# A change to a kernel

A Trainium2 kernel in raw Bass. Each change is traced through the code before it is run; then its result is given, and at the end why.

## The inputs

From the reference program:

~~~python
kernel_name = 'mk_cond_seq_d2_seqx_r2_dd6e07'
~~~

The reference program's inputs, by name, type and shape:

~~~text
x: float32 [8, 1024, 512]
cond_2048: float32 [8, 1024]
mask_BxS_ff1: float32 [8, 1024]
L0_cond_norm_w: float32 [512]
L0_cond_norm_b: float32 [512]
L0_cond_q_w: float32 [512, 512]
L0_cond_q_b: float32 [512]
L0_cond_k_w: float32 [512, 512]
L0_cond_k_b: float32 [512]
L0_cond_v_w: float32 [512, 512]
L0_cond_v_b: float32 [512]
L0_cond_emb_w: float32 [1024, 1024]
L0_cond_emb_b: float32 [1024]
L0_cond_sb_norm_w: float32 [512]
L0_cond_sb_norm_b: float32 [512]
L0_cond_out_w: float32 [512, 512]
L0_cond_out_b: float32 [512]
L1_cond_ln_g: float32 [512]
L1_cond_ln_b: float32 [512]
L1_cond_ada_w: float32 [1536, 1024]
L1_cond_ada_b: float32 [1536]
L1_cond_in_proj_w: float32 [2048, 512]
L1_cond_conv_w: float32 [1024, 4]
L1_cond_conv_b: float32 [1024]
L1_cond_x_proj_w: float32 [96, 1024]
L1_cond_dt_proj_w: float32 [1024, 64]
L1_cond_dt_proj_b: float32 [1024]
L1_cond_A_log: float32 [1024, 16]
L1_cond_D_param: float32 [1024]
L1_cond_out_proj_w: float32 [512, 1024]
~~~

## The kernel

This version passes the check below. Parts that the changes do not touch are left out, as marked.

~~~python
import numpy as np
from contextlib import ExitStack
import concourse.bass as bass
from concourse import mybir
from concourse.alu_op_type import AluOpType as ALU
F32 = mybir.dt.float32
F32R = mybir.dt.float32r
ACT = mybir.ActivationFunctionType
P = 128
B, T, D = 8, 1024, 512
H, HD = 16, 32
TE = 1024
DI, NS, DTR, DC = 1024, 16, 64, 4
XD = DTR + 2 * NS
NT = T // P
KD = D // P
KE = TE // P
ND = DI // P
HG = P // HD
G = D // P
TB = T // 512
DG = 2
ZU = NT * 2
DL = ND // DG
EPS = 1e-5
BIG = 1e6
TILES = HG * NT
HALF = NT // 2
SR = 4
M_LAG, T_LAG, A_LAG = 1, 3, 4
C_LAG = A_LAG + HALF - 1
Y_LAG = C_LAG + 1
PT_BANKS = (4, 5, 7)
AV_KEYS = ((0, 1, 2), (3, 4, 5), (6, 7), ())
N0_STEP, QKV_STEP = 13, 17
N0_UNITS, QK_UNITS, V_UNITS = 2 * KD, 4 * G, NT
FRONT = N0_UNITS + QK_UNITS + V_UNITS
FIRST_V = N0_UNITS + QK_UNITS
STATS_AT, INV_AT, ROOT_AT, SHIFT_AT, NORM_AT = 5, 8, 10, 10, 12
STAGE = 4
def product_step(m):
    return QKV_STEP + m * 47 // 96
def unit_end(i):
    return N0_STEP + i // 2 if i < N0_UNITS else product_step(KD * (i - N0_UNITS) + KD - 1)
def copies_at(at, until=None):
    until = at + 1 if until is None else until
    found = []
    for i in range(FRONT):
        lag = 5 if i < N0_UNITS else 6
        if at <= unit_end(i) + lag < until:
            found.append((unit_end(i) + lag, i, 0))
        if N0_UNITS <= i < FIRST_V and at <= unit_end(i) + 7 < until:
            found.append((unit_end(i) + 7, i, 1))
    return sorted(found)
def stores_at(at, until=None):
    return [u for u in range(QK_UNITS) if at <= unit_end(N0_UNITS + u) + 7 < (at + 1 if until is None else until)]
def qk_of(u):
    return u // (2 * G), (u % (2 * G)) // 2, u % 2
def columns(i, n):
    return slice(i, i + n) if isinstance(i, int) else bass.ds(i, n)
PRO = 10
COLS = {}
# ... lines 63 to 67 left out
NPAR = _at
class Signal:
    def __init__(self, sem, per, first=0):
        self.sem, self.per, self.first = sem, per, first
    def at(self, b, n):
        return self.sem, b * self.per + (n + self.first)
def build(nc, x, condT, mask, params, q_w, k_w, v_w, v_b, emb_w, emb_b, out_w, out_b,
          adaT, ada_b, inT, xpT, dtT, D_row, opT, out):
    ctx = ExitStack()
    with ctx:
        def sb(name, shape):
            return ctx.enter_context(nc.sbuf_tensor(name, shape, F32))
        def sig(name, per, first=0):
            return Signal(ctx.enter_context(nc.semaphore(name)), per, first)
        b_rows = nc.dram_tensor("b_rows", (NS, T), F32).ap()
        gate_rows = nc.dram_tensor("gate_rows", (B, D), F32).ap()
        x1_keep = nc.dram_tensor("x1_keep", (P, NT * D), F32).ap()
        qk_keep = nc.dram_tensor("qk_keep", (4, D, T), F32).ap()
        z_keep = nc.dram_tensor("z_keep", (P, NT * DI), F32).ap()
# ... lines 87 to 96 left out
        X = area_acc[:, 0:NT * D].rearrange("p (n d) -> p n d", n=NT)
        XN = area_u[:, 0:NT * D].rearrange("p (n d) -> p n d", n=NT)
        V = XN
        Y = area_u[:, NT * D:2 * NT * D].rearrange("p (n d) -> p n d", n=NT)
# ... lines 101 to 104 left out
        q_stack = ctx.enter_context(nc.sbuf_tensor("q_stack", [P, 2, T], F32R))
        k_stack = ctx.enter_context(nc.sbuf_tensor("k_stack", [P, 2, T], F32R))
        hi_st = [q_stack[:, r // 2, (r % 2) * 512:(r % 2 + 1) * 512] for r in range(STAGE)]
        lo_st = [k_stack[:, r // 2, (r % 2) * 512:(r % 2 + 1) * 512] for r in range(STAGE)]
        neg_ident = ctx.enter_context(nc.sbuf_tensor("neg_ident", [P, P], F32R))
        part = [area_w2[:, r * 2 * T:(r + 1) * 2 * T].rearrange("p (m d) -> p m d", m=NT // 2) for r in range(2)]
        part.append(area_h[:, 0:2 * T].rearrange("p (m d) -> p m d", m=NT // 2))
        PT = area_h[:, :].rearrange("p (r m c) -> p r m c", r=2, m=NT)
        S = area_s[:, 0:SR * T].rearrange("p (r t) -> p r t", r=SR)
# ... lines 114 to 119 left out
        U = area_u[:, :].rearrange("p (n t) -> p n t", n=ND)
# ... lines 121 to 124 left out
        acc = area_acc[:, :].rearrange("p (n d) -> p n d", n=NT)
        acc_odd = area_acc[:, :].rearrange("p (m e d) -> p m e d", e=2, d=DI)[:, :, 1, :]
        XW = T + 8
        xin = area_h[:, 0:2 * XW].rearrange("p (r t) -> p r t", r=2)
# ... lines 129 to 138 left out
        def col(name, i, n=1):
            at = COLS[name][0]
            return par[:, at + i:at + i + n]
# ... lines 142 to 168 left out
        ps = ctx.enter_context(nc.psum_tensor("ps", [P, 8, 512], F32))
        def banks(i, n=TB):
            return ps[:, i:i + n, :].rearrange("p a c -> p (a c)")
# ... lines 172 to 198 left out
        s_bst = sig("b_rows_stored", 16)
        s_bb = [sig(f"b_row_broadcast{r}", 16 * DG * NS // 2) for r in range(2)]
        s_out = [sig(f"out_stored{r}", 16 * NT // 2, 1) for r in range(2)]
        class Norm:
            def __init__(self, n):
                self.stats = sig(f"{n}_stats", NT)
                self.mv = sig(f"{n}_mean_var", NT)
                self.eps = sig(f"{n}_var_eps", 2)
                self.inv = sig(f"{n}_inverse_var", 2)
                self.rstd = sig(f"{n}_rstd", 2)
                self.shift = sig(f"{n}_mean_rstd", 2)
                self.xhat = sig(f"{n}_xhat", NT)
                self.tp = sig(f"{n}_transposed", 2 * KD)
                self.ready = sig(f"{n}_ready", 2 * KD)
# ... lines 213 to 222 left out
        s_mx = sig("masked_and_max", G * TILES)
        s_ex = sig("exp_ready", G * TILES)
        s_pt = sig("probs_transposed", G * TILES * 2)
        s_pa = sig("probsT_copied_act", G * TILES)
        s_pv = sig("probsT_copied_dve", G * TILES)
        s_av = sig("av_ready", G * HG * 2)
        s_yc = sig("yT_copied", G * HG * 2)
        s_yt = sig("y_transposed", G * HG * 2)
        s_rd = sig("den_reciprocal", G * HG * 2)
        s_yn = sig("y_normalised", G * HG * 2)
        s_op = sig("attn_out_projected", NT)
        s_x1 = sig("x1_ready", NT)
        s_xz = sig("xin_pad_zeroed", 1)
        s_ip = sig("in_projected", ND)
        s_xe = sig("xin_copied", ND)
        s_c0 = sig("conv_last_tap", ND)
        s_cv = sig("conv_step", (DC - 1) * ND)
        s_u = sig("u_ready", ND)
        s_xd = sig("x_dbl_projected", 1)
        s_xde = sig("x_dbl_ready", 1)
        s_ct = sig("c_transposed", 1)
        s_cn = sig("c_ready", 1)
        s_ut = sig("u_transposed", NT)
        s_ai = sig("acc_started", NT)
        s_dp = sig("dt_projected", ND)
        s_dm = sig("dt_clamped", ND)
        s_de = sig("dt_exp", ND)
        s_dl = sig("dt_log", ND)
        s_dt = sig("dt_ready", ND)
        s_du = sig("dtu_ready", ND)
        UN = ND * NS
        s_dbu = sig("dbu_ready", UN, 4 * UN)
        s_da = sig("da_ready", UN, 6 * UN)
        s_h = sig("h_ready", UN, UN + 2)
        s_ht = sig("h_transposed", DG * NS * NT, 2 * UN + NT + 1)
        s_acc = sig("acc_added", UN, 6 * UN)
        s_ev = sig("c_times_h_ready", UN, 8 * UN)
        s_ad = sig("c_times_h_added", 16 * DG * NS)
        s_zp = sig("z_projected", ZU, 1)
        s_zc = sig("z_copied", ZU)
        s_zs = sig("z_stored", 16 * ZU, 1)
        s_zl = [sig(f"z_tile_loaded{r}", 16 * NT // 2) for r in range(2)]
        s_sz = sig("silu_z_ready", NT)
        s_yg = sig("gated", NT, 1)
        s_ygt = sig("gated_transposed", NT)
        s_yge = sig("gatedT_ready", NT)
        s_o = sig("ssm_out_projected", NT, 1)
        s_og = sig("out_gated", NT, 1)
        s_oa = sig("out_ready", NT)
        block = ctx.enter_context(nc.Block())
        @block.sync
        def _(sp):
            for r in range(2):
                sp.sem_inc(s_out[r].sem, s_out[r].first)
            sp.sem_inc(s_zs.sem, s_zs.first)
            sp.dma_start(par[:, :], params).then_inc(s_par.sem, 16)
            sp.dma_start(condc, condT.rearrange("(k p) b -> p k b", p=P)).then_inc(s_par.sem, 16)
            sp.dma_start(ebias[:, 0:2 * D], emb_b.partition_broadcast(B)).then_inc(s_par.sem, 16)
            sp.dma_start(ebias[:, 2 * D:5 * D], ada_b.partition_broadcast(B)).then_inc(s_par.sem, 16)
            sp.dma_start(wdt[0:DTR, :], dtT).then_inc(s_par.sem, 16)
            for k in range(KE):
                sp.dma_start(emb_st[:, k, :], emb_w[k * P:(k + 1) * P, :]).then_inc(s_emb.sem, 16)
                sp.dma_start(ada_st[k], adaT[k * P:(k + 1) * P, :]).then_inc(s_emb.sem, 16)
            sp.wait_ge(s_erb.sem, 1)
            sp.dma_start(gate_rows, erow[:, 4 * D:5 * D]).then_inc(s_gate.sem, 16)
            sp.wait_ge(s_gate.sem, 16)
            sp.wait_ge(s_pro.sem, PRO)
            def load_wq_wk():
                sp.dma_start(wq, q_w.rearrange("(k p) c -> p k c", p=P)).then_inc(s_wqk.sem, 16)
                sp.dma_start(wk, k_w.rearrange("(k p) c -> p k c", p=P)).then_inc(s_wqk.sem, 16)
            def load_wv(inst):
                sp.wait_ge(*s_fp.at(inst, N0_UNITS + QK_UNITS // 2))
                sp.dma_start(wv, v_w.rearrange("(k p) c -> p k c", p=P)).then_inc(s_wv.sem, 16)
            def load_wo(inst):
                sp.wait_ge(*s_fp.at(inst, FIRST_V))
                sp.dma_start(wo, out_w.rearrange("(k p) c -> p k c", p=P)).then_inc(s_wo.sem, 16)
            def store_parts(inst, u):
                w, g, th = qk_of(u)
                sp.wait_ge(*s_hi.at(inst, u + 1))
                sp.dma_start(qk_keep[2 * w, g * P:(g + 1) * P, th * 512:(th + 1) * 512], hi_st[u % STAGE].bitcast(F32)
                             ).then_inc(s_fst[u % STAGE].sem, 16)
                sp.wait_ge(*s_fe.at(inst, N0_UNITS + u + 1))
                sp.dma_start(qk_keep[2 * w + 1, g * P:(g + 1) * P, th * 512:(th + 1) * 512], lo_st[u % STAGE].bitcast(F32)
                             ).then_inc(s_fst[u % STAGE].sem, 16)
            def load_stack(head, slot):
                for w, stack, order in ((0, q_stack, (0, 0, 1, 1)), (1, k_stack, (0, 1, 0, 1))):
                    for c, part in enumerate(order):
                        sp.dma_start(stack[c * HD:(c + 1) * HD, slot, :].bitcast(F32),
                                     qk_keep[2 * w + part, columns(head * HD, HD), :]).then_inc(s_stk[slot].sem, 16)
            def parts_stored(inst):
                for r in range(STAGE):
                    sp.wait_ge(*s_fst[r].at(inst, 32 * QK_UNITS // STAGE))
                    sp.nop(nofuse=True)
            def first_stacks():
                for j in range(2):
                    load_stack(j, j)
# ... lines 319 to 326 left out
            with sp.Fori(0, B) as b:
                sp.wait_ge(*s_o.at(b, 0))
                sp.nop(nofuse=True)
                sp.dma_start(wx, inT[:, 0:DI].rearrange("(k p) c -> p k c", p=P)).then_inc(s_wx.sem, 16)
                with sp.Fori(0, G - 1) as g:
                    for j in range(HG):
                        sp.wait_ge(*s_sc.at(b, g * TILES + (j + 1) * NT))
                        load_stack(g * HG + j + 2, j % 2)
                for j in range(2):
                    sp.wait_ge(*s_sc.at(b, (G - 1) * TILES + (j + 1) * NT))
                    load_stack((G - 1) * HG + j + 2, j)
                sp.wait_ge(*s_av.at(b, G * HG * 2))
                sp.dma_start(wxp, xpT.rearrange("(k p) c -> p k c", p=P)).then_inc(s_xpd.sem, 16)
                sp.dma_start(D_bc, D_row.partition_broadcast(P)).then_inc(s_xpd.sem, 16)
                sp.wait_ge(*s_x1.at(b, NT))
                sp.dma_start(x1_keep, area_acc[:, 0:NT * D]).then_inc(s_x1s.sem, 16)
                sp.dma_start(wz, inT[:, DI:2 * DI].rearrange("(k p) c -> p k c", p=P)).then_inc(s_wz.sem, 16)
                sp.wait_ge(*s_xde.at(b, 1))
                sp.dma_start(b_rows, xdT[DTR:DTR + NS, :]).then_inc(s_bst.sem, 16)
                sp.wait_ge(*s_bst.at(b, 16))
                sp.nop(nofuse=True)
                with sp.Fori(0, NS // 2) as i:
                    for q in range(2):
                        sp.wait_ge(*s_dbu.at(b, i * (2 * DL) + DL * (q - 1)))
                        sp.dma_start(bb[:, q, :], b_rows[bass.ds(i * 2 + q, 1), :].rearrange("a t -> (a t)")
                                     .partition_broadcast(P)).then_inc(s_bb[q].sem, 16)
                for r in range(NS):
                    sp.wait_ge(*s_dbu.at(b, DL * (NS + r - 1)))
                    sp.dma_start(bb[:, r % 2, :], b_rows[r:r + 1, :].rearrange("a t -> (a t)")
                                 .partition_broadcast(P)).then_inc(s_bb[r % 2].sem, 16)
                    if r == 0:
                        sp.wait_ge(*s_zp.at(b, ZU))
                        load_wq_wk()
                    for u in stores_at(DL * r - 5, DL * r - 1):
                        store_parts(b + 1, u)
                        if u == QK_UNITS // 2 - 1:
                            load_wv(b + 1)
                        if u == QK_UNITS - 1:
                            load_wo(b + 1)
                            parts_stored(b + 1)
                first_stacks()
                for half in (1, 0):
                    sp.wait_ge(*s_ad.at(b, 16 * (DG * NS - 1 - half)))
                    sp.nop(nofuse=True)
                    sp.dma_start(wp[:, half * ND // 2:(half + 1) * ND // 2, :],
                                 opT[half * DI // 2:(half + 1) * DI // 2, :].rearrange("(k p) c -> p k c", p=P)
                                 ).then_inc(s_wp[half].sem, 16)
                def load_z(n):
                    sp.dma_start(sz[:, n % 2, :], z_keep[:, n * DI:(n + 1) * DI]).then_inc(s_zl[n % 2].sem, 16)
                def load_x1(n):
                    sp.dma_start(x1t[:, n % 2, :], x1_keep[:, n * D:(n + 1) * D]).then_inc(s_x1l[n % 2].sem, 16)
                sp.wait_ge(*s_zs.at(b, 16 * 4))
                sp.nop(nofuse=True)
                for n in range(2):
                    sp.wait_ge(*s_dbu.at(b, UN - DL * (1 - n)))
                    sp.nop(nofuse=True)
                    load_z(n)
                sp.wait_ge(*s_acc.at(b, UN))
                sp.nop(nofuse=True)
                sp.wait_ge(*s_ev.at(b, UN))
                sp.nop(nofuse=True)
                sp.wait_ge(*s_x1s.at(b, 16))
                sp.nop(nofuse=True)
                sp.wait_ge(*s_zs.at(b, 16 * ZU))
                sp.nop(nofuse=True)
                load_x1(0)
                load_x1(1)
                sp.dma_start(gate_bc, gate_rows[bass.ds(b, 1), :].rearrange("a t -> (a t)").partition_broadcast(P)
                             ).then_inc(s_gbc.sem, 16)
                sp.wait_ge(*s_yg.at(b, 1))
                load_z(2)
                for n in range(NT):
                    if n + 3 < NT:
                        sp.wait_ge(*s_yg.at(b, n + 2))
                        load_z(n + 3)
                    sp.wait_ge(*s_oa.at(b, n + 1))
                    sp.dma_start(out[bass.ds(b, 1), n * P:(n + 1) * P, :].rearrange("a p d -> (a p) d"),
                                 res[:, n % 2, :]).then_inc(s_out[n % 2].sem, 16)
                    if n + 2 < NT:
                        load_x1(n + 2)
# ... lines 407 to 409 left out
        def _(pool):
# ... lines 411 to 415 left out
            pool.memset(xdT[XD:P, :], 0.0).then_inc(s_ones.sem, 1)
            pool.wait_ge(s_ones.sem, 3)
            pool.affine_select(out=ident[:, :], in_=ident[:, :], compare_op=ALU.not_equal, fill=1.0, base=0,
                               pattern=[[-1, P]], channel_multiplier=1).then_inc(s_ones.sem, 1)
            pool.wait_ge(s_ones.sem, 4)
            pool.memset(ones_row, 1.0).then_inc(s_ones.sem, 1)
            pool.wait_ge(s_ones.sem, 5)
            pool.dma_start(wdt[96:97, 0:D], v_b.unsqueeze(0)).then_inc(s_vb.sem, 16)
            pool.wait_ge(s_pro.sem, PRO)
            def load_next(inst):
                at = inst if isinstance(inst, int) else inst & (B - 1)
                pool.dma_start(XN, x[columns(at, 1), :, :].rearrange("a (n p) d -> p (a n) d", p=P)).then_inc(s_xn.sem, 16)
            def load_residual(inst):
                at = inst if isinstance(inst, int) else inst & (B - 1)
                pool.dma_start(X, x[columns(at, 1), :, :].rearrange("a (n p) d -> p (a n) d", p=P)).then_inc(s_x.sem, 16)
                pool.dma_start(ob_bc, out_b.partition_broadcast(P)).then_inc(s_ob.sem, 16)
            def load_mask(inst):
                at = inst if isinstance(inst, int) else inst & (B - 1)
                pool.dma_start(mask_add, mask[columns(at, 1), :].rearrange("a t -> (a t)").partition_broadcast(P)
                               ).then_inc(s_mask.sem, 16)
            load_next(0)
            load_residual(0)
            pool.wait_ge(*n0.xhat.at(0, NT))
            load_mask(0)
            with pool.Fori(0, B) as b:
                pool.wait_ge(*s_x.at(b, 16))
                pool.wait_ge(*s_ob.at(b, 16))
                for n in range(NT):
                    pool.tensor_tensor(X[:, n, :], X[:, n, :], ob_bc[:, :], ALU.add).then_inc(s_xob.sem, 1)
                def inject(r, q, dl, k):
                    if isinstance(r, int) or q == 0:
                        pool.wait_ge(*s_du.at(b, k // (NS * DL) * DL + dl + 1))
                    if dl == 0:
                        pool.wait_ge(*s_bb[q].at(b, (r + (2 - q) if isinstance(r, int) else r * 2 + 2) * 8))
                    pool.wait_ge(*s_h.at(b, (k if isinstance(r, int) else r * (2 * DL) + k) - 1))
                    pool.tensor_tensor(dbu[:, dl % 2, :], U[:, k // (NS * DL) * DL + dl, :], bb[:, q, :], ALU.mult
                                       ).then_inc(s_dbu.sem, 1)
                def add_part(r, slot):
                    pool.wait_ge(*s_ev.at(b, (r + 1) * DL))
                    pool.nop(nofuse=True)
                    if not isinstance(r, int) or r:
                        pool.wait_ge(*s_ad.at(b, r * 16))
                        pool.nop(nofuse=True)
                    dg = r // NS if isinstance(r, int) else 0
                    pool.dma_start(acc_odd[:, :, dg * 512:(dg + 1) * 512], part[slot], accum_op=ALU.add
                                   ).then_inc(s_ad.sem, 16)
                for q in range(2):
                    for dl in range(DL):
                        inject(q, q, dl, q * DL + dl)
                with pool.Fori(1, NS // 2) as i:
                    for q in range(2):
                        for dl in range(DL):
                            inject(i, q, dl, q * DL + dl)
                            if dl == 1:
                                add_part(i * 2 + (q - 2), q)
                pool.wait_ge(*s_dbu.at(b, NS * DL))
                pool.nop(nofuse=True)
                load_next(b + 1)
                for r in range(NS):
                    for dl in range(DL):
                        at = r * DL + dl
                        inject(NS + r, r % 2, dl, NS * DL + at)
                        if dl == 1:
                            add_part(NS + r - 2, r % 2)
                for r in (2 * NS - 2, 2 * NS - 1):
                    add_part(r, 2 * (r % 2))
                pool.wait_ge(*s_da.at(b, UN))
                pool.nop(nofuse=True)
                load_mask(b + 1)
                pool.wait_ge(*s_ygt.at(b, NT))
                pool.nop(nofuse=True)
                load_residual(b + 1)
        @block.scalar
        def _(act):
            act.sem_inc(s_da.sem, s_da.first)
            act.sem_inc(s_ev.sem, s_ev.first)
            act.wait_ge(s_par.sem, 16 * 5)
            nc.scalar.activation(silu_c, condc, ACT.Silu).then_inc(s_silc.sem, 1)
            nc.scalar.activation(negA[:, :], col("alog", 0, ND * NS), ACT.Exp).then_inc(s_ea.sem, 1)
            def root(N, b):
                for hf in range(2):
                    rows = slice(hf * HALF, (hf + 1) * HALF)
                    act.wait_ge(*N.inv.at(b, hf + 1))
                    nc.scalar.activation(rstd[:, rows], rv[:, rows], ACT.Sqrt).then_inc(N.rstd.sem, 1)
            def affine(N, b, gains, shifts, func):
                for hf in range(2):
                    for k in range(KD):
                        act.wait_ge(*N.tp.at(b, hf * KD + k + 1))
                        act.nop(nofuse=True)
                        nc.scalar.activation(xT[:, k, hf * 512:(hf + 1) * 512], ps[:, hf * KD + k, :], func,
                                             scale=gains(k), bias=shifts(k)).then_inc(N.ready.sem, 1)
            def normalise_next(inst, n):
                act.wait_ge(*n0.shift.at(inst, n // HALF + 1))
                act.nop(nofuse=True)
                nc.scalar.activation(XN[:, n, :], XN[:, n, :], ACT.Identity, scale=rstd[:, n:n + 1], bias=nmr[:, n:n + 1]
                                     ).then_inc(n0.xhat.sem, 1)
            def copy_unit(inst, i, low):
                if not low:
                    act.wait_ge(*s_fp.at(inst, i + 1))
                    act.nop(nofuse=True)
                bank = 6 + i % 2
                if i < N0_UNITS:
                    hf, k = divmod(i, KD)
# ... lines 519 to 521 left out
                if i >= FIRST_V:
                    n = i - FIRST_V
                    at = 0 if isinstance(inst, int) else (inst & (B - 1)) * NT
                    nc.scalar.activation(V[:, n, :], ps[:, bank, :], ACT.Identity,
                                         scale=par[:, columns(at + (COLS["mask"][0] + n), 1)]).then_inc(s_fe.sem, 1)
# ... lines 527 to 548 left out
            with act.Fori(0, B) as b:
                nc.scalar.activation(warm[:, :], negA[:, 0:1], ACT.Exp).then_inc(s_warm.sem, 1)
                def attend_act(g, last):
                    for s in range(M_LAG, TILES + T_LAG):
# ... lines 553 to 558 left out
                        if t >= 0:
# ... lines 560 to 564 left out
                                elif half == 0:
                                    for r in range(2):
                                        act.wait_ge(*s_out[r].at(b, 0))
                            c = t % HALF
                            nc.scalar.activation(PT[:, (t // HALF) % 2, HALF:NT, c * P:(c + 1) * P],
                                                 ps[:, PT_BANKS[(2 * t + 1) % 3], :].rearrange("p (m c) -> p m c", m=HALF),
                                                 ACT.Copy).then_inc(s_pa.sem, 1)
                with act.Fori(0, G - 1) as g:
                    attend_act(g, False)
                attend_act(G - 1, True)
                root(n1, b)
                affine(n1, b, lambda k: gain0[:, bass.ds(b * KD + k, 1)], lambda k: shift0[:, bass.ds(b * KD + k, 1)],
                       ACT.Silu)
                root(n2, b)
                affine(n2, b, lambda k: gain1[:, bass.ds(b * KD + k, 1)], lambda k: shift1[:, bass.ds(b * KD + k, 1)],
                         ACT.Identity)
                act.wait_ge(*s_xz.at(b, 1))
                for n in range(ND + 1):
                    if n < ND:
                        act.wait_ge(*s_ip.at(b, n + 1))
                        if n >= 2:
                            act.wait_ge(*s_cv.at(b, (DC - 1) * (n - 1)))
                        nc.scalar.activation(xin[:, n % 2, DC - 1:DC - 1 + T], banks(2 * (n % 4)), ACT.Copy
                                             ).then_inc(s_xe.sem, 1)
                        if n >= 2:
                            act.wait_ge(*s_u.at(b, n - 1))
                        nc.scalar.activation(cv[:, n % 2, :], banks(2 * (n % 4)), ACT.Identity,
                                             scale=col("cw", n * DC + DC - 1), bias=col("cb", n)).then_inc(s_c0.sem, 1)
                    m = n - 1
                    if m >= 0:
                        act.wait_ge(*s_cv.at(b, (DC - 1) * (m + 1)))
                        nc.scalar.activation(U[:, m, :], cv[:, m % 2, :], ACT.Silu).then_inc(s_u.sem, 1)
                act.wait_ge(*s_xd.at(b, 1))
                nc.scalar.activation(xdT[0:XD, :], banks(0)[0:XD, :], ACT.Copy).then_inc(s_xde.sem, 1)
                for dg in range(DG):
                    def scale_by_c(r, n, slot):
                        rr = dg * NS + r
                        if n == 1 and (not isinstance(rr, int) or rr >= 2):
                            act.wait_ge(*s_ad.at(b, rr * 16 - 16))
                            act.nop(nofuse=True)
                        act.wait_ge(*s_ht.at(b, rr * NT + (n + 1)))
                        act.nop(nofuse=True)
                        nc.scalar.activation(part[slot][:, n // 2, :], ps[:, 5, :], ACT.Identity,
                                             scale=C_nat[:, n, columns(r, 1)]
                                             ).then_inc(s_ev.sem, 1)
                    def decay(r, tiles=range(DL), z_unit=None, z_bank=None, slot=None):
                        if slot is None:
                            slot = (r - 1) % 2
                        for dl in tiles:
                            k = (dg * NS + r) * DL + dl
                            if isinstance(r, int) and r == 0:
                                act.wait_ge(*s_dt.at(b, dg * DL + dl + 1))
                                act.nop(nofuse=True)
                            act.wait_ge(*s_h.at(b, k - 1))
                            act.nop(nofuse=True)
                            a_col = r + (dg * DL + dl) * NS
                            a_col = negA[:, a_col:a_col + 1] if isinstance(r, int) else negA[:, bass.ds(a_col, 1)]
                            nc.scalar.activation(banks(2 * (dl % 2)), dT[:, dl, :], ACT.Exp, scale=a_col
                                                 ).then_inc(s_da.sem, 1)
                            if dl and (not isinstance(r, int) or r):
                                scale_by_c(r - 1, 2 * dl - 1, slot)
                            if dl == 0 and (not isinstance(r, int) or r > 1):
                                scale_by_c(r - 2, NT - 1, 1 - slot)
                            if dl == 1 and z_unit is not None:
                                keep_z(z_unit, z_bank)
                            if dg and r * DL + dl == ROOT_AT:
                                root(n0, b + 1)
                            if dg and NORM_AT <= r * DL + dl < NORM_AT + NT:
                                normalise_next(b + 1, r * DL + dl - NORM_AT)
                            if dg:
                                for _, i, low in copies_at(r * DL + dl):
                                    copy_unit(b + 1, i, low)
                    def keep_z(k, bank):
                        act.wait_ge(*s_zp.at(b, k + 1))
                        act.nop(nofuse=True)
                        act.wait_ge(*s_zs.at(b, k * 16))
                        act.nop(nofuse=True)
                        nc.scalar.activation(z_st[:, :], ps[:, bank, :], ACT.Copy).then_inc(s_zc.sem, 1)
                        act.wait_ge(*s_zc.at(b, k + 1))
                        act.nop(nofuse=True)
                        act.dma_start(z_keep[:, columns(k * 512, 512)], z_st[:, :]).then_inc(s_zs.sem, 16)
# ... lines 646 to 656 left out
                    if dg == 0:
                        with act.Fori(0, NS // 2 - 1) as i:
                            decay(i * 2 + 2, z_unit=i * 2, z_bank=6, slot=1)
                            decay(i * 2 + 3, z_unit=i * 2 + 1, z_bank=7, slot=0)
                        scale_by_c(NS - 2, NT - 1, 0)
                        keep_z(ZU - 2, 6)
# ... lines 663 to 687 left out
        def _(dve):
# ... lines 689 to 693 left out
            dve.wait_ge(s_er.sem, 1)
            v.tensor_tensor(erow, ps[0:B, 0:5, :].rearrange("p a c -> p (a c)"), ebias, ALU.add).then_inc(s_erb.sem, 1)
            dve.wait_ge(s_ec.sem, 1)
            v.tensor_copy(ecol.rearrange("p s k b -> p (s k b)"), ps[:, 5, 0:4 * KD * B]).then_inc(s_pro.sem, 1)
            dve.wait_ge(s_pro.sem, 1)
            at = 1
            for scale_i, shift_i, w, bb_, gain, shift in ((0, 1, "sw", "sb", gain0, shift0), (3, 2, "lg", "lb", gain1, shift1)):
                def by_b(a):
                    return a[:, :].rearrange("p (b k) -> p k b", k=KD)
                def chan(name):
                    return col(name, 0, KD).unsqueeze(2).to_broadcast([P, KD, B])
# ... lines 705 to 708 left out
                dve.wait_ge(s_pro.sem, at + 3)
                v.tensor_tensor(by_b(shift), prod, ecol[:, shift_i], ALU.add).then_inc(s_pro.sem, 1)
                dve.wait_ge(s_pro.sem, at + 4)
                at += 4
# ... lines 713 to 716 left out
            def row_stats(N, src, n):
                v.bn_stats(stats[:, n, :], src[:, n, :]).then_inc(N.stats.sem, 1)
            def inverse_var(N, b, hf):
                rows = slice(hf * HALF, (hf + 1) * HALF)
                for n in range(hf * HALF, (hf + 1) * HALF):
                    dve.wait_ge(*N.stats.at(b, n + 1))
                    dve.nop(nofuse=True)
                    v.bn_aggr(mv[:, n, :], stats[:, n, :]).then_inc(N.mv.sem, 1)
                dve.wait_ge(*N.mv.at(b, (hf + 1) * HALF))
                v.tensor_scalar_add(rv[:, rows], mv[:, rows, 1], EPS).then_inc(N.eps.sem, 1)
                dve.wait_ge(*N.eps.at(b, hf + 1))
                v.reciprocal(rv[:, rows], rv[:, rows]).then_inc(N.inv.sem, 1)
            def normalise(N, b, src, hf):
                rows = slice(hf * HALF, (hf + 1) * HALF)
                dve.wait_ge(*N.rstd.at(b, hf + 1))
                v.scalar_tensor_tensor(out=nmr[:, rows], in0=mv[:, rows, 0], scalar=-1.0, in1=rstd[:, rows],
                                       op0=ALU.mult, op1=ALU.mult).then_inc(N.shift.sem, 1)
                dve.wait_ge(*N.shift.at(b, hf + 1))
                for n in range(hf * HALF, (hf + 1) * HALF):
                    v.tensor_scalar(xhat[:, n, :], src[:, n, :], rstd[:, n:n + 1], nmr[:, n:n + 1],
                                    ALU.mult, ALU.add).then_inc(N.xhat.sem, 1)
            def shift_next(inst, hf):
                rows = slice(hf * HALF, (hf + 1) * HALF)
                dve.wait_ge(*n0.rstd.at(inst, hf + 1))
                v.scalar_tensor_tensor(out=nmr[:, rows], in0=mv[:, rows, 0], scalar=-1.0, in1=rstd[:, rows],
                                       op0=ALU.mult, op1=ALU.mult).then_inc(n0.shift.sem, 1)
# ... lines 743 to 749 left out
            with dve.Fori(0, B) as b:
                dve.wait_ge(*s_mask.at(b, 16))
                v.tensor_scalar(mask_add, mask_add, -1.0, BIG, ALU.add, ALU.mult).then_inc(s_madd.sem, 1)
                dve.wait_ge(*s_madd.at(b, 1))
                dve.nop(nofuse=True)
                def attend_dve(g, last):
                    for s in range(M_LAG, TILES + Y_LAG):
                        t = s - M_LAG
                        if t < TILES:
# ... lines 759 to 762 left out
                            v.tensor_tensor_reduce(out=S[:, t % SR, :], in0=banks(2 * (t % 2)), in1=mask_add,
                                                   scale=-1.0, scalar=3.0e38, op0=ALU.add, op1=ALU.min,
                                                   accum_out=negmax[:, t:t + 1]).then_inc(s_mx.sem, 1)
                        t = s - Y_LAG
                        if t >= 0 and t % HALF == HALF - 1:
                            half = t // HALF
                            j, hf = half // 2, half % 2
# ... lines 770 to 776 left out
                        t = s - C_LAG
                        if 0 <= t < TILES and t % HALF == HALF - 1:
                            half = t // HALF
                            dve.wait_ge(*s_av.at(b, g * (2 * HG) + half + 1))
# ... lines 781 to 787 left out
                        if 0 <= t < TILES:
# ... lines 789 to 797 left out
                            v.tensor_copy(PT[:, (t // HALF) % 2, 0:HALF, c * P:(c + 1) * P],
                                          ps[:, PT_BANKS[2 * t % 3], :].rearrange("p (m c) -> p m c", m=HALF)
                                          ).then_inc(s_pv.sem, 1)
                        if last and s == TILES - HALF - 1 + Y_LAG + 1:
                            dve.wait_ge(*s_yn.at(b, G * HG * 2 - 1))
                            for n in range(HALF):
                                row_stats(n1, Y, n)
                            inverse_var(n1, b, 0)
                with dve.Fori(0, G - 1) as g:
                    attend_dve(g, False)
                attend_dve(G - 1, True)
# ... lines 809 to 814 left out
                for n in range(NT):
                    dve.wait_ge(*s_op.at(b, n + 1))
                    dve.wait_ge(*s_xob.at(b, n + 1))
                    v.tensor_tensor(X[:, n, :], ps[:, n, :], X[:, n, :], ALU.add).then_inc(s_x1.sem, 1)
                    dve.wait_ge(*s_x1.at(b, n + 1))
                    row_stats(n2, X, n)
# ... lines 821 to 827 left out
                for n in range(ND):
                    dve.wait_ge(*s_c0.at(b, n + 1))
                    for i in range(DC - 1):
                        if i:
                            dve.wait_ge(*s_cv.at(b, (DC - 1) * n + i))
                        v.scalar_tensor_tensor(out=cv[:, n % 2, :], in0=xin[:, n % 2, i:i + T],
                                               scalar=col("cw", n * DC + i), in1=cv[:, n % 2, :],
                                               op0=ALU.mult, op1=ALU.add).then_inc(s_cv.sem, 1)
                def clip(n):
                    dve.wait_ge(*s_dp.at(b, n + 1))
                    v.tensor_scalar(dtmp[:, n % DL, :], banks(2 * (n % DL)), col("dtb", n), 30.0,
                                    ALU.add, ALU.min).then_inc(s_dm.sem, 1)
                dve.wait_ge(*s_xpd.at(b, 32))
                dve.wait_ge(*s_x1s.at(b, 16))
# ... lines 842 to 852 left out
                dve.wait_ge(*s_cn.at(b, 1))
                for dg in range(DG):
                    clip(dg * DL + 2)
                    clip(dg * DL + 3)
                    def dt_and_dtu(dl):
                        n = dg * DL + dl
                        dve.wait_ge(*s_dl.at(b, n + 1))
                        v.scalar_tensor_tensor(out=dT[:, dl, :], in0=banks(2 * dl), scalar=col("dtb", n),
                                               in1=dtmp[:, dl, :], op0=ALU.add, op1=ALU.max).then_inc(s_dt.sem, 1)
                        dve.wait_ge(*s_dt.at(b, n + 1))
                        v.tensor_tensor(U[:, n, :], U[:, n, :], dT[:, dl, :], ALU.mult).then_inc(s_du.sem, 1)
                    def scan(r, q, dl):
                        k = (dg * NS + r) * DL + dl
                        dve.wait_ge(*s_da.at(b, k + 1))
                        dve.wait_ge(*s_dbu.at(b, k + 1))
                        if dl == 0:
                            dve.wait_ge(*s_ht.at(b, NT * (dg * NS + r - 1)))
                        v.tensor_tensor_scan(out=hs[:, q, dl, :], data0=banks(2 * (dl % 2)), data1=dbu[:, dl % 2, :],
                                             initial=0.0, op0=ALU.mult, op1=ALU.add).then_inc(s_h.sem, 1)
                    def add(r, n):
                        k = (dg * NS + r) * DL + n // 2
                        dve.wait_ge(*s_ht.at(b, (dg * NS + r) * NT + (n + 1)))
                        dve.wait_ge(*s_acc.at(b, k + 1 - DL))
                        part = acc[:, n, dg * 512:(dg + 1) * 512]
                        c_col = C_nat[:, n, r:r + 1] if isinstance(r, int) else C_nat[:, n, bass.ds(r, 1)]
                        v.scalar_tensor_tensor(out=part, in0=ps[:, 4, :], scalar=c_col, in1=part,
                                               op0=ALU.mult, op1=ALU.add).then_inc(s_acc.sem, 1)
                    def scan_and_add(r, q):
                        for dl in range(DL):
                            scan(r, q, dl)
                            add(r - 1, 2 * dl)
                            if dg:
                                at = r * DL + dl
                                if STATS_AT <= at < STATS_AT + HALF:
                                    if at == STATS_AT:
                                        dve.wait_ge(*s_xn.at(b + 1, 16))
                                    row_stats(n0, XN, 2 * (at - STATS_AT))
                                    row_stats(n0, XN, 2 * (at - STATS_AT) + 1)
                                if at == INV_AT:
                                    inverse_var(n0, b + 1, 0)
                                    inverse_var(n0, b + 1, 1)
                                if at == SHIFT_AT:
                                    shift_next(b + 1, 0)
                                    shift_next(b + 1, 1)
                    dt_and_dtu(0)
                    dt_and_dtu(1)
                    scan(0, 0, 0)
                    dt_and_dtu(2)
                    scan(0, 0, 1)
                    dt_and_dtu(3)
                    scan(0, 0, 2)
                    scan(0, 0, 3)
                    if dg == 0:
                        with dve.Fori(0, NS // 2 - 1) as i:
                            scan_and_add(i * 2 + 1, 1)
                            scan_and_add(i * 2 + 2, 0)
                        scan_and_add(NS - 1, 1)
                    else:
                        for r in range(1, NS):
                            scan_and_add(r, r % 2)
                    for n in range(0, NT, 2):
                        add(NS - 1, n)
                        if dg + 1 < DG and n in (4, 6):
                            clip((dg + 1) * DL + (n == 6))
                dve.wait_ge(*s_acc.at(b, UN))
                dve.wait_ge(*s_ad.at(b, 16 * DG * NS))
                dve.wait_ge(*s_gbc.at(b, 16))
                for s in range(NT + 2):
                    if s < NT:
                        dve.wait_ge(*s_sz.at(b, s + 1))
                        v.tensor_tensor(acc[:, s, :], acc[:, s, :], sz[:, s % 2, :], ALU.mult).then_inc(s_yg.sem, 1)
                    t = s - 2
                    if t >= 0:
                        dve.wait_ge(*s_o.at(b, t + 1))
                        if t >= 2:
                            dve.wait_ge(*s_out[t % 2].at(b, 16 * (t // 2)))
                        v.tensor_tensor(res[:, t % 2, :], ps[:, 6 + t % 2, :], gate_bc, ALU.mult
                                        ).then_inc(s_og.sem, 1)
                        dve.wait_ge(*s_og.at(b, t + 1))
                        dve.wait_ge(*s_x1l[t % 2].at(b, 16 * (t // 2 + 1)))
                        v.tensor_tensor(res[:, t % 2, :], res[:, t % 2, :], x1t[:, t % 2, :], ALU.add
                                        ).then_inc(s_oa.sem, 1)
        @block.tensor
        def _(pe):
            pe.sem_inc(s_ht.sem, s_ht.first)
            pe.sem_inc(s_zp.sem, s_zp.first)
            pe.sem_inc(s_o.sem, s_o.first)
            def mm(out, lhsT, rhs, k, last):
                return nc.tensor.matmul(out, lhsT, rhs, start=(k == 0), stop=(k == last))
            pe.wait_ge(s_silc.sem, 1)
            pe.wait_ge(s_emb.sem, 16 * 2 * KE)
            for k in range(KE):
                for c in range(2):
                    mm(ps[0:B, c, :], silu_c[:, k, :], emb_st[:, k, c * 512:(c + 1) * 512], k, KE - 1)
                for c in range(3):
                    last = mm(ps[0:B, 2 + c, :], silu_c[:, k, :], ada_st[k][:, c * 512:(c + 1) * 512], k, KE - 1)
            last.then_inc(s_er.sem, 1)
            pe.wait_ge(s_erb.sem, 1)
            pe.wait_ge(s_ones.sem, 4)
            for c in range(4 * KD):
                last = nc.tensor.transpose(ps[:, 5, c * B:(c + 1) * B], erow[:, c * P:(c + 1) * P], ident[0:B, 0:B])
            last.then_inc(s_ec.sem, 1)
            def norm_pe(N, b):
                for hf in range(2):
                    pe.wait_ge(*N.xhat.at(b, (hf + 1) * HALF))
                    for k in range(KD):
                        for c in range(HALF):
                            last = nc.tensor.transpose(ps[:, hf * KD + k, c * P:(c + 1) * P],
                                                       xhat[:, hf * HALF + c, k * P:(k + 1) * P], ident[:, :])
                        last.then_inc(N.tp.sem, 1)
            def n0_unit(inst, i):
                if i >= 2:
                    pe.wait_ge(*s_fe.at(inst, i - 1))
                hf, k = divmod(i, KD)
                pe.wait_ge(*n0.xhat.at(inst, (hf + 1) * HALF))
                for c in range(HALF):
                    last = nc.tensor.transpose(ps[:, 6 + i % 2, c * P:(c + 1) * P],
                                               XN[:, hf * HALF + c, k * P:(k + 1) * P], ident[:, :])
                last.then_inc(s_fp.sem, 1)
# ... lines 972 to 991 left out
            def front_step(inst, e):
                for i in range(N0_UNITS):
                    if N0_STEP + i // 2 == e:
                        n0_unit(inst, i)
                for u in range(QK_UNITS):
                    if unit_end(N0_UNITS + u) + 2 == e:
                        pe.wait_ge(*s_hi.at(inst, u + 1))
                        nc.tensor.matmul(ps[:, 6 + u % 2, :], neg_ident[:, :], hi_st[u % STAGE], start=False, stop=True,
                                         skip_group_check=True).then_inc(s_fs.sem, 1)
                for m in range(KD * (QK_UNITS + V_UNITS)):
                    if product_step(m) == e:
                        qkv_product(inst, m)
            pe.wait_ge(s_vb.sem, 16)
            pe.wait_ge(s_ni.sem, 1)
            for e in range(NS * DL):
                front_step(0, e)
            with pe.Fori(0, B) as b:
                def scores(g, s):
                    j, n = s // NT, s % NT
                    if n == 0:
                        pe.wait_ge(*s_stk[j % 2].at(b, g * 256 + 128 * (j // 2 + 1)))
                    if s >= 2 or not isinstance(g, int) or g:
                        pe.wait_ge(*s_mx.at(b, g * TILES + s - 1))
                    for th in range(TB):
                        done = mm(ps[:, 2 * (s % 2) + th, :], q_stack[:, j % 2, n * P:(n + 1) * P],
                                  k_stack[:, j % 2, th * 512:(th + 1) * 512], 0, 0)
                    done.then_inc(s_sc.sem, 1)
                def attend_pe(g, last_group):
                    for s in range(TILES + Y_LAG):
# ... lines 1021 to 1051 left out
                        t = s - C_LAG
                        if t >= 0 and t % HALF == HALF - 1:
                            half = t // HALF
                            pe.wait_ge(*s_yc.at(b, g * (2 * HG) + half + 1))
                            nc.tensor.transpose(ps[:, 6, P:2 * P], yT[:, half % 2, :], ident[:, :]
                                                ).then_inc(s_yt.sem, 1)
                        if not last_group and s >= Y_LAG + TILES - 2:
                            scores(g + 1, s - (Y_LAG + TILES - 2))
                scores(0, 0)
# ... lines 1061 to 1090 left out
                def project_dt(n):
                    for th in range(TB):
                        done = mm(ps[:, 2 * (n % DL) + th, :], wdt[0:DTR, n * P:(n + 1) * P],
                                  xdT[0:DTR, th * 512:(th + 1) * 512], 0, 0)
                    done.then_inc(s_dp.sem, 1)
# ... lines 1096 to 1112 left out
                pe.wait_ge(*s_ai.at(b, NT))
                for dg in range(DG):
                    if dg:
                        pe.wait_ge(*s_acc.at(b, dg * NS * DL))
                        pe.wait_ge(*s_ev.at(b, dg * NS * DL))
                        pe.wait_ge(*s_zc.at(b, ZU))
                    project_dt(dg * DL + 2)
# ... lines 1120 to 1123 left out
                    for r in range(dg * NS, (dg + 1) * NS):
                        pe.wait_ge(*s_h.at(b, (r + 1) * DL))
                        for n in range(NT):
                            pe.wait_ge(*(s_ev if n % 2 else s_acc).at(b, r * DL + n // 2))
                            for dl in range(DL):
                                last = nc.tensor.transpose(ps[:, 4 + n % 2, dl * P:(dl + 1) * P],
# ... lines 1130 to 1134 left out
                            if dg == 0:
                                if step == 0 and r >= 2:
                                    pe.wait_ge(*s_zc.at(b, r - 1))
                                last = mm(ps[:, 6 + r % 2, :], xT[:, step, (r // 2) * P:(r // 2 + 1) * P],
# ... lines 1139 to 1141 left out
                            if dg:
                                front_step(b + 1, (r - NS) * DL + step)
                            if r == NS - 1 and step in (1, 2):
                                project_dt(DL + (step == 2))
                pe.wait_ge(*s_acc.at(b, UN))
                pe.wait_ge(*s_fe.at(b + 1, FRONT))
                for s in range(NT + 1):
# ... lines 1149 to 1158 left out
                    if t >= 0:
# ... lines 1160 to 1162 left out
                        for i in range(ND):
                            k = (i + ND // 2) % ND
                            if t == 0 and i % (ND // 2) == 0:
                                pe.wait_ge(*s_wp[k // (ND // 2)].at(b, 16))
                            last = mm(ps[:, 6 + t % 2, :], ygT[:, t % 2, k, :], wp[:, k, :], i, ND - 1)
                        last.then_inc(s_o.sem, 1)
    return nc
def kernel(**inputs):
    import concourse.bacc as bacc
    from concourse.bass_utils import run_bass_kernel_spmd
    def get(name):
        return np.asarray(inputs[name])
    def cols(a):
        return a.reshape(-1, P).T
# ... lines 1177 to 1197 left out
    args = [nc.dram_tensor(name, a.shape, mybir.dt.from_np(a.dtype), kind="ExternalInput").ap()
            for name, a in arrays.items()]
    args.append(nc.dram_tensor("out", (B, T, D), F32, kind="ExternalOutput").ap())
# ... lines 1201 to 1204 left out
~~~

## The check

Each version is built for the chip and then run in the instruction-level simulator with its race detector on. The run must end, and the outputs must be finite and agree with the reference within bounds. A version can fail by a data race, a semaphore race, a deadlock, NaN or inf, wrong values, a read of memory that it has not written, or a refusal by the build. The simulator fills memory that was never written with NaN and refuses most reads of bytes that still belong to an earlier tile. The race detector takes semaphore waits and drains, with what follows from them, as order. Queue order serves between TensorE's matmuls and transposes, except in the row-tile case below; on another engine it does not order a compute instruction's write after an earlier compute instruction's read, whatever the distance. It also counts as data races, when nothing orders them, two engines on one PSUM bank and 32-partition quadrant, reads included; two matmuls from different row tiles of one tiling mode into one bank and quadrant; and two Pool instructions in which different Q7 cores both read or both write the same 16 partitions, the cores being counted from each operand's start partition. A wait on an engine's compute instruction covers its earlier compute instructions. Most reads of SBUF or PSUM bytes last written under another tensor's name are refused, padding included.

## Change 1, to the kernel above

~~~diff
--- before.py
+++ after.py
@@ -257,7 +257,7 @@
         s_ht = sig("h_transposed", DG * NS * NT, 2 * UN + NT + 1)
         s_acc = sig("acc_added", UN, 6 * UN)
         s_ev = sig("c_times_h_ready", UN, 8 * UN)
-        s_ad = sig("c_times_h_added", 16 * DG * NS)
+        s_ad = sig("c_times_h_added", 32 * DG * NS)
         s_zp = sig("z_projected", ZU, 1)
         s_zc = sig("z_copied", ZU)
         s_zs = sig("z_stored", 16 * ZU, 1)
@@ -366,7 +366,7 @@
                             parts_stored(b + 1)
                 first_stacks()
                 for half in (1, 0):
-                    sp.wait_ge(*s_ad.at(b, 16 * (DG * NS - 1 - half)))
+                    sp.wait_ge(*s_ad.at(b, 32 * (DG * NS - 1 - half)))
                     sp.nop(nofuse=True)
                     sp.dma_start(wp[:, half * ND // 2:(half + 1) * ND // 2, :],
                                  opT[half * DI // 2:(half + 1) * DI // 2, :].rearrange("(k p) c -> p k c", p=P)
@@ -450,24 +450,20 @@
                     pool.wait_ge(*s_h.at(b, (k if isinstance(r, int) else r * (2 * DL) + k) - 1))
                     pool.tensor_tensor(dbu[:, dl % 2, :], U[:, k // (NS * DL) * DL + dl, :], bb[:, q, :], ALU.mult
                                        ).then_inc(s_dbu.sem, 1)
-                def add_part(r, slot):
-                    pool.wait_ge(*s_ev.at(b, (r + 1) * DL))
+                def add_part(r, slot, hf):
+                    pool.wait_ge(*s_ev.at(b, r * DL + 2 * (hf + 1)))
                     pool.nop(nofuse=True)
                     if not isinstance(r, int) or r:
-                        pool.wait_ge(*s_ad.at(b, r * 16))
+                        pool.wait_ge(*s_ad.at(b, r * 32 + 16 * (hf - 1)))
                         pool.nop(nofuse=True)
                     dg = r // NS if isinstance(r, int) else 0
-                    pool.dma_start(acc_odd[:, :, dg * 512:(dg + 1) * 512], part[slot], accum_op=ALU.add
-                                   ).then_inc(s_ad.sem, 16)
-                for q in range(2):
+                    pool.dma_start(acc_odd[:, 2 * hf:2 * hf + 2, dg * 512:(dg + 1) * 512],
+                                   part[slot][:, 2 * hf:2 * hf + 2, :], accum_op=ALU.add).then_inc(s_ad.sem, 16)
+                for r in range(NS):
                     for dl in range(DL):
-                        inject(q, q, dl, q * DL + dl)
-                with pool.Fori(1, NS // 2) as i:
-                    for q in range(2):
-                        for dl in range(DL):
-                            inject(i, q, dl, q * DL + dl)
-                            if dl == 1:
-                                add_part(i * 2 + (q - 2), q)
+                        inject(r, r % 2, dl, r * DL + dl)
+                        if r >= 2 and dl % 2 == 0:
+                            add_part(r - 2, r % 2, dl // 2)
                 pool.wait_ge(*s_dbu.at(b, NS * DL))
                 pool.nop(nofuse=True)
                 load_next(b + 1)
@@ -475,10 +471,11 @@
                     for dl in range(DL):
                         at = r * DL + dl
                         inject(NS + r, r % 2, dl, NS * DL + at)
-                        if dl == 1:
-                            add_part(NS + r - 2, r % 2)
+                        if dl % 2 == 0:
+                            add_part(NS + r - 2, r % 2, dl // 2)
                 for r in (2 * NS - 2, 2 * NS - 1):
-                    add_part(r, 2 * (r % 2))
+                    for hf in range(2):
+                        add_part(r, 2 * (r % 2), hf)
                 pool.wait_ge(*s_da.at(b, UN))
                 pool.nop(nofuse=True)
                 load_mask(b + 1)
@@ -600,7 +597,7 @@
                     def scale_by_c(r, n, slot):
                         rr = dg * NS + r
                         if n == 1 and (not isinstance(rr, int) or rr >= 2):
-                            act.wait_ge(*s_ad.at(b, rr * 16 - 16))
+                            act.wait_ge(*s_ad.at(b, rr * 32 - 32))
                             act.nop(nofuse=True)
                         act.wait_ge(*s_ht.at(b, rr * NT + (n + 1)))
                         act.nop(nofuse=True)
@@ -915,7 +912,7 @@
                         if dg + 1 < DG and n in (4, 6):
                             clip((dg + 1) * DL + (n == 6))
                 dve.wait_ge(*s_acc.at(b, UN))
-                dve.wait_ge(*s_ad.at(b, 16 * DG * NS))
+                dve.wait_ge(*s_ad.at(b, 32 * DG * NS))
                 dve.wait_ge(*s_gbc.at(b, 16))
                 for s in range(NT + 2):
                     if s < NT:
~~~

### Trace

1. The diff, hunk by hunk.
- Signal: `s_ad` period per instance goes from 16 * 32 = 512 to `32 * DG * NS` = 1024.
- sync: the wait ahead of the `wp` loads becomes 32 * (31 - half).
- Pool: `add_part` takes `hf`. It waits on `s_ev` at r * 4 + 2 * (hf + 1) and on `s_ad` at r * 32 + 16 * (hf - 1), and moves two of the four `m` blocks of `part[slot]` into `acc_odd`.
- Pool, first group: the `Fori` over `inject` is unrolled over r = 0..15, with `add_part` at dl 0 and 2.
- Pool, second group and tail: the same split.
- ScalarE: `scale_by_c` waits on `s_ad` at rr * 32 - 32.
- VectorE: the closing wait becomes 32 * 32 = 1024.
- No new tensor, bank or semaphore.

2. Shapes. `acc_odd[:, 2 * hf:2 * hf + 2, dg * 512:(dg + 1) * 512]` is [128, 2, 512], and `part[slot][:, 2 * hf:2 * hf + 2, :]` is [128, 2, 512]. `part[2]` from `area_h[:, 0:2 * T]` has the same form. An accumulating DMA issued from Pool is the legal engine for it. The partitions remain dim 0 on both sides. Operands are sound.

3. The `s_ev` counts. `scale_by_c(r, n, slot)` runs for n = 1, 3, 5, 7 and writes `part[slot][:, n // 2, :]`, one increment each. Half 0 holds blocks 0 and 1, which n = 1 and 3 write: r * 4 + 2. Half 1 needs n = 7: r * 4 + 4. The new waits give r * 4 + 2 and r * 4 + 4, so each half is written before its DMA reads it.

4. Unrolled `inject` with integer r. The row wait is `(r + (2 - q)) * 8`: r = 0 gives 16, r = 1 gives 16, r = 6 gives 64 (rows 0, 2, 4, 6 on slot 0), r = 15 gives 128. Slot q receives 16 per row, so these match. `s_h` waits for k - 1 with k = r * 4 + dl, as in the loop form with r * 8 + q * 4 + dl. `s_du` is now waited for in odd rows as well, at dl + 1, already satisfied. `U` index: k // 64 * 4 + dl = dl. No fault.

5. Could the new placement deadlock? At r = 2, after `inject(2, 0, 0, 8)`, Pool waits for `s_ev` >= 2. ScalarE reaches n = 3 of row 0 in `decay(1)` at dl = 2, which needs `s_h` of early row 1 elements, whose `dbu` Pool has already issued. After `inject(2, 0, 2, 10)` Pool waits for `s_ev` >= 4, which `decay(2)` at dl = 0 supplies through `scale_by_c(r - 2, NT - 1, ...)`. In `decay(r)`, n = 1 of row r - 1 needs `s_ad` at 32 * (r - 2), so rows up to r - 3 must be added. Pool issues the last half of row r - 3 after `inject(r - 1, ., 2)`, ahead of row r's injects. For r = 15 this is row 12, issued during row 14. No cycle among the printed lines.

6. Now the order among the accumulates. Number the DMAs j = 2 * r + hf, so j earlier ones exist when DMA j is about to be issued. The wait is `pool.wait_ge(*s_ad.at(b, r * 32 + 16 * (hf - 1)))`, which is 16 * (j - 1): one DMA short of all that have been issued. Before, `s_ad.at(b, r * 16)` was all of them. Is the DMA left out of the count able to supply increments to the very wait?

7. First trips, b = 0.
- DMA 0 (r 0, hf 0): r is 0, so there is no wait on `s_ad`.
- DMA 1 (r 0, hf 1): no wait on `s_ad` either. DMA 0 may still be in flight; the `s_ev` and `dbu` waits between them say nothing about its completion.
- DMA 2 (r 1, hf 0): waits for 16. DMA 0 and DMA 1 can both be in flight, and both add to the one semaphore. The value 16 can come from DMA 0, from DMA 1, or from some engines of each.

Middle trip, r = 8, hf = 1: j = 17, wait 256 with 17 DMAs issued (272 possible). DMA 16 was admitted at 240, so DMAs 15 and 16 may overlap, and either can bring the count to 256. Last, r = 31, hf = 1: j = 63, wait 992 with 1008 possible; the same.

8. Does the Pool queue close this? The Trainium skill's page on DMA says that two DMAs through the same engine are not ordered in their writes, that nothing orders them across the 16 engines, and that two in flight on one semaphore let a wait for the earlier one pass on the later one's increments; its rule is one semaphore per slot in flight. DMA 0 and DMA 1 are such a pair. No other semaphore tells the halves apart: both use `.then_inc(s_ad.sem, 16)`. The passing code keeps separate semaphores where two overlapping transfers are waited for one by one, such as `s_zl`, `s_x1l` and `s_out` per parity. The question is therefore not closed; the wait can be met by different increments.

9. What the wait guards. DMA 2 accumulates into `acc_odd` blocks 0 and 1, the bytes of DMA 0. If DMA 1's increments meet the wait, DMAs 0 and 2 may read and write the same bytes together, and an addition may be lost. So a data race follows from the same fault. Should the halves land in order, the bytes would come out right.

10. The other waits on `s_ad`.
- ScalarE at rr * 32 - 32, n = 1: row rr - 1 has its last half issued only when complete in `part`, and row rr cannot be issued before n = 1 and 3 of rr are written. So at most 2 * rr DMAs are issued at this point, while the wait asks for 2 * (rr - 1).

Row rr - 1's DMAs may already be issued: its half 0 needs only n = 3 of that row. Pool then admits DMA 2 * (rr - 1) at 16 * (2 * rr - 3), so DMA 2 * rr - 3 may be outstanding beside it. This wait is ambiguous as well, and guards the rewrite of `part[slot]`.
- sync at 32 * 30 = 960 for half 1: DMA 60 (r 30, hf 0) is admitted at 944, so DMA 60 can stand in for DMA 59. Ambiguous too.
- VectorE at 1024: all 64 DMAs of the instance, none beyond them until the next instance. Exact.

11. The period 1024 matches 64 DMAs of 16, so instance b starts on the right base. The unwaited DMAs of row 0 in the next instance come behind the VectorE wait for the full count through the later chain of signals. Nothing further there.

12. Weighing. Shapes, `s_ev` counts, row waits and progress hold. The fault lies in `s_ad`: from r = 1, hf = 0 the wait stands one DMA behind with two in flight on one semaphore, which is present on every schedule as an ambiguity. The overlapping accumulate is a data race from the same fault. The forecast is a semaphore race at the `s_ad` wait ahead of the third accumulate, with a data race on `acc_odd` as the next likeliest report.

Verdict before the run: it fails with a semaphore race (chance of passing: 8 in 100).

### Result

The version failed with a semaphore race.

~~~text
SemaphoreRace: Pool (I-921) waits for semaphore $210 c_times_h_added >= 16, which can be met by Pool (I-885) (incremented it to 16) and also by Pool (I-900) (incremented it to 32): on hardware the wait may pass after either.
~~~

## Trying a fix

Step 7 found it: I-921 is the wait for 16 ahead of DMA 2; likely I-885 is DMA 0 and I-900 DMA 1, both in flight on $210. Each half needs its own count. Waiting for both halves would serialise them; step 10's sync and ScalarE waits need both counts.

~~~diff
--- before.py
+++ after.py
@@ -258,5 +258,5 @@
         s_acc = sig("acc_added", UN, 6 * UN)
         s_ev = sig("c_times_h_ready", UN, 8 * UN)
-        s_ad = sig("c_times_h_added", 32 * DG * NS)
+        s_ad = [sig(f"c_times_h_added{r}", 16 * DG * NS) for r in range(2)]
         s_zp = sig("z_projected", ZU, 1)
         s_zc = sig("z_copied", ZU)
@@ -367,6 +367,7 @@
                 first_stacks()
                 for half in (1, 0):
-                    sp.wait_ge(*s_ad.at(b, 32 * (DG * NS - 1 - half)))
-                    sp.nop(nofuse=True)
+                    for hf in range(2):
+                        sp.wait_ge(*s_ad[hf].at(b, 16 * (DG * NS - 1 - half)))
+                        sp.nop(nofuse=True)
                     sp.dma_start(wp[:, half * ND // 2:(half + 1) * ND // 2, :],
                                  opT[half * DI // 2:(half + 1) * DI // 2, :].rearrange("(k p) c -> p k c", p=P)
@@ -455,9 +456,9 @@
                     pool.nop(nofuse=True)
                     if not isinstance(r, int) or r:
-                        pool.wait_ge(*s_ad.at(b, r * 32 + 16 * (hf - 1)))
+                        pool.wait_ge(*s_ad[hf].at(b, r * 16))
                         pool.nop(nofuse=True)
                     dg = r // NS if isinstance(r, int) else 0
                     pool.dma_start(acc_odd[:, 2 * hf:2 * hf + 2, dg * 512:(dg + 1) * 512],
-                                   part[slot][:, 2 * hf:2 * hf + 2, :], accum_op=ALU.add).then_inc(s_ad.sem, 16)
+                                   part[slot][:, 2 * hf:2 * hf + 2, :], accum_op=ALU.add).then_inc(s_ad[hf].sem, 16)
                 for r in range(NS):
                     for dl in range(DL):
@@ -598,6 +599,7 @@
                         rr = dg * NS + r
                         if n == 1 and (not isinstance(rr, int) or rr >= 2):
-                            act.wait_ge(*s_ad.at(b, rr * 32 - 32))
-                            act.nop(nofuse=True)
+                            for hf in range(2):
+                                act.wait_ge(*s_ad[hf].at(b, rr * 16 - 16))
+                                act.nop(nofuse=True)
                         act.wait_ge(*s_ht.at(b, rr * NT + (n + 1)))
                         act.nop(nofuse=True)
@@ -913,5 +915,6 @@
                             clip((dg + 1) * DL + (n == 6))
                 dve.wait_ge(*s_acc.at(b, UN))
-                dve.wait_ge(*s_ad.at(b, 32 * DG * NS))
+                for hf in range(2):
+                    dve.wait_ge(*s_ad[hf].at(b, 16 * DG * NS))
                 dve.wait_ge(*s_gbc.at(b, 16))
                 for s in range(NT + 2):
~~~

Half hf of row r now waits for exactly the r earlier DMAs of that half, so each semaphore has one DMA in flight. A later increment follows those that the ScalarE and sync waits count, and VectorE takes all 512 of each. The two halves touch disjoint blocks and may still overlap. New risks are one more semaphore, a left-out use of s_ad, and a second fault in the unrolled Pool loop; none is visible in the printed lines. Chance of passing: 86 in 100.

The patched version passed the check.

The pass confirms that with one count per half none of the `s_ad` waits is reported and that the run ends; the patched version was not run on a chip. The patch cures the fault and keeps the overlap of the halves. ScalarE's wait at n = 1 needs both counts because it is the only one ahead of the writes of all four blocks. Blocks 2 and 3, which half 1 reads, are written from n = 5 on, so the wait for `s_ad[1]` could also stand there.

## Why change 1 failed

The rule is that a wait must not be met by different increments. One that the wait does not count is safe if it is ordered after the wait or after those that it counts. The Trainium skill's DMA page gives the reason: the later DMA's early engines can fill the count.

Before the change, `s_ad.at(b, r * 16)` counted every earlier accumulate of the instance, so one was in flight at a time.

A chip could be harmed on some timings: the third accumulate could begin before the first lands on the same `acc_odd` blocks, and that page says a write that lands between an accumulate's read and its write is lost. That was not run.

The trace in hindsight. Steps 6 to 8 decided it and hold. The message confirms the ambiguity for the first such wait only. The data race of step 9 and the ambiguous ScalarE and sync waits of step 10 were not reported. The patched version removes the ground for all of them: each half waits for all its own earlier accumulates of the instance, and ScalarE and sync wait for both halves. The chain that step 11 does not name runs through `s_h`: ahead of its first accumulate of the next instance Pool's `inject` waits for scans of that instance, which VectorE issues after its full wait on `s_ad`.

To carry over. When one accumulating DMA is split into two that may be in flight together, compare each wait on the shared semaphore with the number already issued; if it asks for fewer, check whether a later DMA that is ordered neither after the wait nor after the counted ones can supply the missing count. If it can, give each transfer in flight its own semaphore, or wait for all that were issued.
